# A change to a kernel

A Trainium2 kernel in raw Bass. Each change is traced through the code before it is run; then its result is given, and at the end why.

## The inputs

The reference program's inputs, by name, type and shape:

~~~text
x: float32 [8, 512, 512]
ctx_1024: float32 [8, 77, 512]
mask_BxSxS2_ik1: int32 [8, 512, 77]
L0_attn_w_qkv: float32 [512, 1536]
L0_attn_w_out: float32 [512, 512]
L0_xattn_W_q: float32 [512, 512]
L0_xattn_b_q: float32 [512]
L0_xattn_W_k: float32 [512, 512]
L0_xattn_b_k: float32 [512]
L0_xattn_W_v: float32 [512, 512]
L0_xattn_b_v: float32 [512]
L0_xattn_W_o: float32 [512, 512]
L0_xattn_b_o: float32 [512]
L0_ffn_kernel: float32 [512, 512]
L0_ffn_bias: float32 [512]
L0_ffn_a: float32 [512, 16]
L0_ffn_b: float32 [16, 512]
~~~

## The kernel

This version passes the check below. Parts that the changes do not touch are left out, as marked.

~~~python
from contextlib import ExitStack
import numpy as np
import concourse.bass as bass
from concourse import mybir
F32 = mybir.dt.float32
F32R = mybir.dt.float32r
I32 = mybir.dt.int32
ALU = mybir.AluOpType
ACT = mybir.ActivationFunctionType
AX = mybir.AxisListType
P = 128
B, S, D = 8, 512, 512
NT = S // P
NC = D // P
MIX_HEADS, MIX_HD = 8, 64
PAIRS = 2
XH, XHD = 16, 32
KEYS = 77
GROUPS = D // P
GH = XH // GROUPS
GK = GH * KEYS
KC = [(0, 103), (103, 103), (206, 102)]
# ... lines 23 to 27 left out
def nth(batch, per_batch, index):
    return batch * per_batch + (index + 1)
def two_back(batch, per_batch, index):
    return batch * per_batch + max(index - 1, 0)
def wait_reuse(eng, sem, value):
    if not isinstance(value, int) or value > 0:
        eng.wait_ge(sem, value)
# ... lines 35 to 45 left out
def prepare_mixing(nc, w_qkv, w_out, dft_forward, dft_inverse, ident, w_spec, w_back):
    with ExitStack() as ctx:
        sb = lambda n, s, d=F32: ctx.enter_context(nc.sbuf_tensor(n, s, d))
        sem = lambda n: ctx.enter_context(nc.semaphore(n))
# ... lines 50 to 54 left out
        turned = [ctx.enter_context(nc.psum_tensor(f"turned{n}", [P, NC, P], F32)) for n in range(2)]
# ... lines 56 to 122 left out
def mix_tokens(nc, x, x1_dram, ident, sigma, w_spec, w_back, half_power):
    with ExitStack() as ctx:
        sb = lambda n, s, d=F32: ctx.enter_context(nc.sbuf_tensor(n, s, d))
        ps = lambda n, s: ctx.enter_context(nc.psum_tensor(n, s, F32))
        sem = lambda n: ctx.enter_context(nc.semaphore(n))
# ... lines 128 to 167 left out
        def _(sp):
# ... lines 169 to 172 left out
            def finish(i):
                wait_reuse(sp, r_added, nth(i - 1, NT, NT - 1))
                sp.dma_start(x_res[:], x[i].rearrange("(t p) d -> p t d", p=P)).then_inc(xres_loaded, 16)
                for t in range(NT):
                    sp.wait_ge(x1_ready, nth(i, NT, t))
                    sp.dma_start(x1_dram[i, t * P:(t + 1) * P, :], x1_sb[:, t % 2, :]).then_inc(x1_stored[t % 2], 16)
# ... lines 179 to 190 left out
            for n in range(2):
                sp.wait_ge(x1_stored[n], 16 * B * NT // 2)
        @block.tensor
        def _(pe):
# ... lines 195 to 203 left out
            def project(i, half, s, p, h):
                bank, filled, free, done = {
# ... lines 206 to 215 left out
                split_matmuls(nc, bank[h][:], pieces).then_inc(filled, 1)
# ... lines 217 to 224 left out
            def step(i, half, has_next, has_last):
# ... lines 226 to 252 left out
        def _(act):
# ... lines 254 to 265 left out
            def step(i, half, has_next, has_last):
                copy_v(i, 0, 0)
                copy_v(i, 0, 1)
                if has_next:
                    for c in range(NC):
                        split_x(i + 1, 1 - half, c)
                copy_v(i, 1, 0)
                copy_v(i, 1, 1)
                for p in range(PAIRS):
                    for h in range(2):
                        split_vals(i, p, h)
# ... lines 277 to 280 left out
        def _(pool):
            def root(i, t):
                pool.wait_ge(var_eps, nth(i, NT, t))
                wait_reuse(pool, x1_ready, two_back(i, NT, t))
                nc.gpsimd.tensor_tensor(rstd[:, t % 2:t % 2 + 1], ve[:, t % 2:t % 2 + 1], half_power[:],
                                        ALU.pow).then_inc(rstd_ready, 1)
            def sum_vals(i, p, h):
# ... lines 288 to 290 left out
                nc.gpsimd.tensor_tensor(vals[:, h, :], qs[:, 2 * h, :], qs[:, 2 * h + 1, :],
                                        ALU.subtract if h else ALU.add).then_inc(vals_summed, 1)
# ... lines 293 to 297 left out
            def step(i, half, has_next, has_last):
                if has_last:
                    root(i - 1, 0)
                sum_vals(i, 0, 0)
                if has_last:
                    root(i - 1, 1)
                sum_vals(i, 0, 1)
                if has_last:
                    root(i - 1, 2)
                    root(i - 1, 3)
                remainder(i, 0, 0)
                remainder(i, 0, 1)
                sum_vals(i, 1, 0)
                sum_vals(i, 1, 1)
                remainder(i, 1, 0)
                remainder(i, 1, 1)
# ... lines 314 to 317 left out
        def _(dve):
# ... lines 319 to 333 left out
            def scan(i, p):
# ... lines 335 to 338 left out
                nc.vector.tensor_tensor_scan(state[:, 1, :], kv[:, 1, :], kv[:, 3, :], 0.0, ALU.add,
                                             ALU.add).then_inc(scanned, 1)
# ... lines 341 to 351 left out
            def add_residual(i, t):
# ... lines 353 to 357 left out
                nc.vector.tensor_tensor(r_sb[:, k, :], out_ps[:], x_res[:, t, :], ALU.add).then_inc(r_added, 1)
# ... lines 359 to 365 left out
                nc.vector.tensor_scalar(ve[:, k:k + 1], mv[:, k, 1:2], EPS, None, ALU.add).then_inc(var_eps, 1)
# ... lines 367 to 372 left out
            def step(i, half, has_next, has_last):
                def turned(c):
# ... lines 375 to 406 left out
def build_mixing(nc, x, w_qkv, w_out, dft_forward, dft_inverse, ident_dram, sign_dram, x1_dram):
    with ExitStack() as ctx:
        sb = lambda n, s, d=F32: ctx.enter_context(nc.sbuf_tensor(n, s, d))
# ... lines 410 to 429 left out
def prepare_attention(nc, ins, ident, w_q, w_o, w_ffn, k_dram, v_dram, bias_v):
# ... lines 431 to 433 left out
    with ExitStack() as ctx:
        sb = lambda n, s, d=F32: ctx.enter_context(nc.sbuf_tensor(n, s, d))
        ps = lambda n, s: ctx.enter_context(nc.psum_tensor(n, s, F32))
        sem = lambda n: ctx.enter_context(nc.semaphore(n))
# ... lines 438 to 446 left out
        top, top_all = sb("top", [P, 1]), sb("top_all", [P, 1])
# ... lines 448 to 450 left out
        turned = [ps(f"turned_b{n}", [P, NC * P]) for n in range(2)]
        prod = [ps(f"prod_b{n}", [P, D]) for n in range(2)]
        ctx_loaded, kv_loaded, qo_loaded, ffn_loaded = sem("ctx_loaded"), sem("kv_loaded"), sem("qo_loaded"), sem("ffn_loaded")
        turned_ready, turned_copied = sem("turned_b"), sem("turned_b_copied")
        prod_ready, prod_used = sem("prod_b"), sem("prod_b_used")
        k_biased, k_hi_ready, k_lo_ready = sem("k_biased"), sem("k_hi_ready"), sem("k_lo_ready")
        v_hi_ready, v_lo_ready = sem("v_hi_ready"), sem("v_lo_ready")
        stored = [sem(f"kv_stored{n}") for n in range(2)]
        w_hi_ready = sem("w_hi_ready")
        top_ready, top_spread, scale_ready, per_ready = sem("top_ready"), sem("top_spread"), sem("scale_ready"), sem("per_ready")
        quantized, merged_ready, merged_hi, merged_lo = sem("quantized"), sem("merged_ready"), sem("merged_hi"), sem("merged_lo")
# ... lines 462 to 531 left out
        def _(act):
            at, size = tiles[NC]
            for c in range(NC):
                act.wait_ge(turned_ready, 2 * c + 1)
                nc.scalar.activation(ctxT[:, c, 0:at], turned[c % 2][:], ACT.Copy).then_inc(turned_copied, 1)
# ... lines 537 to 539 left out
            nc.scalar.activation(aT[:], turned[0][0:RANK, :], ACT.Copy).then_inc(turned_copied, 1)
# ... lines 541 to 556 left out
        def _(pool):
            pool.wait_ge(top_ready, 1)
            nc.gpsimd.partition_all_reduce(top_all[:], top[:], P, bass.bass_isa.ReduceOp.max).then_inc(top_spread, 1)
# ... lines 560 to 565 left out
        def _(dve):
# ... lines 567 to 569 left out
            for n in range(NKEY):
# ... lines 571 to 575 left out
                nc.vector.tensor_scalar(k_val[:, n % 2, :], prod[n % 2][:, 0:half_rows], bias_k[:, c:c + 1],
                                        float(XHD) ** -0.5, ALU.add, ALU.mult).then_inc(k_biased, 1)
# ... lines 578 to 593 left out
            nc.vector.tensor_scalar(quant[:], raw_f[:], per_scale[:], ROUND_MAGIC, ALU.mult, ALU.add).then_inc(quantized, 1)
# ... lines 595 to 599 left out
            for c in range(NC):
                n = NKEY + NVAL + c
                dve.wait_ge(prod_ready, n + 1)
                wait_reuse(dve, merged_lo, c - 1)
                nc.vector.tensor_tensor(merged[:, c % 2, :], prod[n % 2][:], quant[:, c, :], ALU.add).then_inc(merged_ready, 1)
                dve.wait_ge(merged_ready, c + 1)
                dve.sem_inc(prod_used, 1)
# ... lines 607 to 621 stand in the diff
        return self.before + (self.at[use] + 1)
    def freed(self, use):
        return self.before + (self.at[use] - 1)
def attend(nc, ins, out, x1_dram, k_dram, v_dram, ident, half_power, w_q, w_o, w_ffn, bias_q, bias_v, bias_o, bias_f):
    with ExitStack() as ctx:
        sb = lambda n, s, d=F32: ctx.enter_context(nc.sbuf_tensor(n, s, d))
        ps = lambda n, s: ctx.enter_context(nc.psum_tensor(n, s, F32))
        sem = lambda n: ctx.enter_context(nc.semaphore(n))
        pair = lambda n, s: [sb(f"{n}_hi", s, F32R), sb(f"{n}_lo", s, F32R)]
        x1 = sb("x1", [P, NT, D])
        mask = sb("mask", [P, NT, KEYS], I32)
        hidden = sb("hidden", [P, NT, KEYS], I32)
        masked = sb("masked", [P, KEYS])
        k_block, v_block = pair("k_block", [P, GROUPS, GK]), pair("v_block", [KC[0][1], len(KC), GROUPS, P])
# ... lines 636 to 642 stand in the diff
        y, x2, res2, y_out = sb("y", [P, 2, D]), sb("x2", [P, 2, D]), sb("res2", [P, 2, D]), sb("y_out", [P, 2, D])
        stats, mv = sb("stats", [P, 2, 6]), sb("mv", [P, 2, 2])
        ve, rstd = sb("ve", [P, 2]), sb("rstd", [P, 2])
        score_ps = ps("score_ps", [P, GROUPS, 512])
# ... lines 647 to 653 stand in the diff
        scored, hid, topped, exped, totalled, normed = (sem("scored"), sem("hid"), sem("topped"), sem("exped"),
                                                       sem("per_total_ready"), sem("normed"))
        turned, turned_hi, turned_lo = sem("turned_p"), sem("pT_hi_ready"), sem("pT_lo_ready")
        added, stat_done, stat_seen, aggr_done = sem("y_added"), sem("stat_done"), sem("stat_seen"), sem("aggr_done")
        var_eps, rstd_ready, x2_ready, y_ready = sem("var_eps_b"), sem("rstd_b"), sem("x2_ready"), sem("y_ready")
# ... lines 659 to 669 stand in the diff
        @block.sync
        def _(sp):
            def load_mask(i):
# ... lines 673 to 681 stand in the diff
                    src = k_dram[part].rearrange("(g j d) r -> j d g r", j=GH, d=XHD)
                    for j in range(GH):
                        sp.dma_start(k_block[part][j * XHD:(j + 1) * XHD, :, j * KEYS:(j + 1) * KEYS].bitcast(F32),
                                     src[j][:, :, bass.ds(i * KEYS, KEYS)]).then_inc(k_loaded, 16)
            def load_values(i):
                wait_reuse(sp, oT_hi, i * NC)
                for part in range(2):
                    src = v_dram[part].rearrange("r (g j d) -> r g j d", g=GROUPS, j=GH)
                    for j, c, row, key, n in v_pieces():
                        sp.dma_start(v_block[part][row:row + n, c, :, j * XHD:(j + 1) * XHD].bitcast(F32),
                                     src[bass.ds(i * KEYS + key, n)][:, :, j, :]).then_inc(v_loaded, 16)
# ... lines 693 to 725 stand in the diff
        def _(pe):
            def turn_x1(i, s, c):
                if c == 0:
                    pe.wait_ge(x1_loaded, nth(i, 1, 0) * 16)
                use = f"X{c}"
                wait_reuse(pe, freed, s.freed(use))
                for t in range(NT):
                    last = nc.tensor.transpose(shared_ps[s.bank(use)][:, t * P:(t + 1) * P],
                                               x1[:, t, c * P:(c + 1) * P], ident[:])
                last.then_inc(filled, 1)
            def project_q(i, s, c):
                use = f"Q{c}"
                if c == 0:
                    pe.wait_ge(x1T_hi, nth(i, NC, NC - 1))
                    pe.wait_ge(freed, s.filled("X3"))
                wait_reuse(pe, freed, s.freed(use))
                pieces = [([w[:, k, c * P:(c + 1) * P] for w in w_q], [x[:, k, :] for x in x1T]) for k in range(NC)]
                split_matmuls(nc, shared_ps[s.bank(use)][:], pieces).then_inc(filled, 1)
            def score(i, s, t, h):
# ... lines 745 to 751 stand in the diff
                    last = split_matmuls(nc, score_ps[:, g, 0:GK],
                                         [([q[:, g, tok] for q in qT], [k[:, g, :] for k in k_block])])
                last.then_inc(scored, 1)
            def turn_probs(i, t, c):
                if c == 0:
                    pe.wait_ge(normed, nth(i, NT * 2, 2 * t + 1))
                wait_reuse(pe, turned_lo, i * NT * 3 + (t * 3 + c - 1))
                at, size = KC[c]
                n = (t * 3 + c) % 2
                for g in range(GROUPS):
# ... lines 762 to 767 stand in the diff
                    pe.wait_ge(v_loaded, nth(i, 1, 0) * (16 * 2 * len(list(v_pieces()))))
                    pe.wait_ge(turned_lo, nth(i, NT * 3, NT * 3 - 1))
                    pe.wait_ge(turned_hi, nth(i, NT * 3, NT * 3 - 1))
                wait_reuse(pe, freed, s.freed(use))
                pieces = [([v[0:size, c, g, :] for v in v_block], [p[0:size, c, g, :] for p in pT])
                          for c, (_, size) in enumerate(KC)]
                split_matmuls(nc, shared_ps[s.bank(use)][:], pieces).then_inc(filled, 1)
            def project_o(i, s, t):
# ... lines 776 to 782 stand in the diff
                split_matmuls(nc, shared_ps[s.bank(use)][:], pieces).then_inc(filled, 1)
            def turn_x2(i, s, t):
                use = f"T{t}"
                pe.wait_ge(x2_ready, nth(i - 1, NT, t))
                wait_reuse(pe, freed, s.freed(use))
                for c in range(NC):
                    last = nc.tensor.transpose(shared_ps[s.bank(use)][:, c * P:(c + 1) * P],
                                               x2[:, t % 2, c * P:(c + 1) * P], ident[:])
                last.then_inc(filled, 1)
            def project_f(i, s, t):
                use = f"F{t}"
                pe.wait_ge(x2T_hi, nth(i - 1, NT, t))
                pe.wait_ge(freed, s.filled(f"T{t}"))
# ... lines 796 to 850 stand in the diff
            def split_x1(i, s, c):
                use = f"X{c}"
                act.wait_ge(filled, s.filled(use))
                nc.scalar.activation(x1T[0][:, c, :], shared_ps[s.bank(use)][:], ACT.Copy).then_inc(x1T_hi, 1)
            def split_q(i, s, c):
                use = f"Q{c}"
# ... lines 857 to 872 stand in the diff
                size = KC[c][1]
                nc.scalar.activation(pT[0][0:size, c, :, t * P:(t + 1) * P], turn_ps[(t * 3 + c) % 2][0:size, :, :],
                                     ACT.Copy).then_inc(turned_hi, 1)
            def split_o(i, s, g):
                use = f"V{g}"
                act.wait_ge(filled, s.filled(use))
                nc.scalar.activation(oT[0][:, g, :], shared_ps[s.bank(use)][:], ACT.Identity,
                                     bias=bias_v[:, g:g + 1]).then_inc(oT_hi, 1)
            def split_x2(i, s, t):
                use = f"T{t}"
# ... lines 883 to 920 stand in the diff
            def root(i, use):
                n = LN.index(use) % 2
                pool.wait_ge(var_eps, ln_count(i, use))
                nc.gpsimd.tensor_tensor(rstd[:, n:n + 1], ve[:, n:n + 1], half_power[:], ALU.pow).then_inc(rstd_ready, 1)
            def normalize_probs(i, t, h):
                pool.wait_ge(totalled, nth(i, NT, t))
                pool.wait_ge(exped, nth(i, NT * XH, t * XH + XH - 1))
                heads = XH // 2
# ... lines 929 to 980 stand in the diff
            nc.vector.memset(masked[:], MASKED).then_inc(masked_set, 1)
            for tile in (*k_block, *v_block):
                nc.vector.memset(tile[:].bitcast(F32), 0.0).then_inc(blocks_cleared, 1)
            dve.wait_ge(masked_set, 1)
            def remainder(s, use, hi_ready, count, hi, lo, psum):
                dve.wait_ge(hi_ready, count)
                nc.vector.tensor_tensor(lo, psum, hi.bitcast(F32), ALU.subtract).then_inc(freed, 1)
            def split_x1(i, s, c):
                remainder(s, f"X{c}", x1T_hi, nth(i, NC, c), x1T[0][:, c, :], x1T[1][:, c, :],
                          shared_ps[s.bank(f"X{c}")][:])
            def biased_remainder(hi_ready, count, hi, lo, psum, bias):
                dve.wait_ge(hi_ready, count)
                nc.vector.scalar_tensor_tensor(out=lo, in0=psum, scalar=bias, in1=hi.bitcast(F32), op0=ALU.add,
                                               op1=ALU.subtract).then_inc(freed, 1)
            def split_q(i, s, c):
                biased_remainder(q_hi, nth(i, NC, c), qT[0][:, c, :], qT[1][:, c, :], shared_ps[s.bank(f"Q{c}")][:],
                                 bias_q[:, c:c + 1])
            def split_o(i, s, g):
                biased_remainder(oT_hi, nth(i, NC, g), oT[0][:, g, :], oT[1][:, g, :], shared_ps[s.bank(f"V{g}")][:],
                                 bias_v[:, g:g + 1])
            def split_x2(i, s, t):
                remainder(s, f"T{t}", x2T_hi, nth(i - 1, NT, t), x2T[0][:], x2T[1][:],
                          shared_ps[s.bank(f"T{t}")][:].rearrange("p (c n) -> p c n", c=NC))
            def split_probs(i, t, c):
                size = KC[c][1]
                dve.wait_ge(turned_hi, nth(i, NT * 3, 3 * t + c))
                tok = slice(t * P, (t + 1) * P)
                nc.vector.tensor_tensor(pT[1][0:size, c, :, tok], turn_ps[(t * 3 + c) % 2][0:size, :, :],
                                        pT[0][0:size, c, :, tok].bitcast(F32), ALU.subtract).then_inc(turned_lo, 1)
            def find_hidden(i):
                dve.wait_ge(mask_loaded, nth(i, 1, 0) * 16)
                wait_reuse(dve, hid, i * NT * 2)
                nc.vector.tensor_scalar(hidden[:], mask[:], 0.0, None, ALU.is_equal).then_inc(hidden_ready, 1)
            def softmax_top(i, t, h):
# ... lines 1015 to 1022 left out
                wait_reuse(dve, exped, i * NT * XH + (t - 1) * XH)
                nc.vector.tensor_reduce(top[:, t % 2, h * 8:(h + 1) * 8].rearrange("p (g j) -> p g j", j=GH), s4, AX.X,
                                        ALU.max, negate=True).then_inc(topped, 1)
            def invert_totals(i, t):
                dve.wait_ge(exped, nth(i, NT * XH, t * XH + XH - 1))
                wait_reuse(dve, normed, i * NT * 2 + 2 * (t - 1))
                nc.vector.reciprocal(per_total[:, t % 2, :], total[:, t % 2, :]).then_inc(totalled, 1)
            def add(i, s, use, residual, res_ready, res_count):
                n = LN.index(use) % 2
                dve.wait_ge(filled, s.filled(use))
# ... lines 1033 to 1035 left out
                else:
                    before = LN[LN.index(use) - 2]
                    dve.wait_ge(x2_ready if before[0] == "O" else y_ready, nth(i - 1, NT, int(before[1])))
                nc.vector.tensor_tensor(y[:, n, :], shared_ps[s.bank(use)][:], residual, ALU.add).then_inc(added, 1)
                dve.wait_ge(added, ln_count(i, use))
                dve.sem_inc(freed, 1)
                nc.vector.bn_stats(stats[:, n, :], y[:, n, :]).then_inc(stat_done, 1)
                dve.wait_ge(stat_done, ln_count(i, use))
                dve.sem_inc(stat_seen, 1)
                nc.vector.bn_aggr(mv[:, n, :], stats[:, n, :]).then_inc(aggr_done, 1)
                dve.wait_ge(aggr_done, ln_count(i, use))
                nc.vector.tensor_scalar(ve[:, n:n + 1], mv[:, n, 1:2], EPS, None, ALU.add).then_inc(var_eps, 1)
            def add_o(i, s, t):
                add(i, s, f"O{t}", res1[:, t, :], res1_ready, nth(i - 1, NT, t))
            def add_f(i, s, t):
                add(i, s, f"F{t}", res2[:, t % 2, :], res2_ready, nth(i - 1, NT, t))
            def normalize(i, use, target, ready):
                n = LN.index(use) % 2
                dve.wait_ge(rstd_ready, ln_count(i, use))
                nc.vector.tensor_scalar(target, y[:, n, :], mv[:, n, 0:1], rstd[:, n:n + 1], ALU.subtract,
                                        ALU.mult).then_inc(ready, 1)
            def normalize_o(i, t):
                wait_reuse(dve, res2_ready, two_back(i - 1, NT, t))
                wait_reuse(dve, x2T_hi, two_back(i - 1, NT, t))
                normalize(i, f"O{t}", x2[:, t % 2, :], x2_ready)
            def normalize_f(i, t):
                wait_reuse(dve, y_stored[t % 2], (i - 1) * 32 + 16 * (t // 2))
                normalize(i, f"F{t}", y_out[:, t % 2, :], y_ready)
# ... lines 1064 to 1131 stand in the diff
        sb = lambda n, s, d=F32: ctx.enter_context(nc.sbuf_tensor(n, s, d))
        ident, half_power = sb("ident_b", [P, P]), sb("half_power_b", [P, 1])
        bias_q, bias_v = sb("bias_q", [P, NC]), sb("bias_v", [P, NC])
        bias_o, bias_f = sb("bias_o", [P, D]), sb("bias_f", [P, D])
        w_q, w_o, w_ffn = ([sb(f"{w}_{k}", [P, NC, D], F32R) for k in ("hi", "lo")] for w in ("w_q", "w_o", "w_ffn"))
        k_dram = nc.dram_tensor("keys_split", (2, D, B * KEYS), F32).ap()
        v_dram = nc.dram_tensor("values_split", (2, B * KEYS, D), F32).ap()
        wide = lambda b: b.rearrange("(a n) -> a n", a=1).to_broadcast([P, D])
        rows = lambda b: b.rearrange("(c p) -> p c", p=P)
        load_constants(nc, ctx, [(ident, ident_dram), (bias_q, rows(ins["b_q"])), (bias_v, rows(ins["b_v"])),
                                 (bias_o, wide(ins["b_o"])), (bias_f, wide(ins["bias"]))], [(half_power, -0.5)], "b")
        prepare_attention(nc, ins, ident, w_q, w_o, w_ffn, k_dram, v_dram, bias_v)
        attend(nc, ins, out, x1_dram, k_dram, v_dram, ident, half_power, w_q, w_o, w_ffn, bias_q, bias_v, bias_o, bias_f)
def build(nc, ins, out):
    x1_dram = nc.dram_tensor("x1_between", (B, S, D), F32).ap()
    build_mixing(nc, ins["x"], ins["w_qkv"], ins["w_out"], ins["dft_forward"], ins["dft_inverse"], ins["identity"],
                 ins["product_sign"], x1_dram)
    build_attention(nc, ins, out, ins["identity"], x1_dram)
_INS = {"x": "x", "ctx": "ctx_1024", "mask": "mask_BxSxS2_ik1", "w_qkv": "L0_attn_w_qkv", "w_out": "L0_attn_w_out",
        "W_q": "L0_xattn_W_q", "b_q": "L0_xattn_b_q", "W_k": "L0_xattn_W_k", "b_k": "L0_xattn_b_k",
        "W_v": "L0_xattn_W_v", "b_v": "L0_xattn_b_v", "W_o": "L0_xattn_W_o", "b_o": "L0_xattn_b_o",
        "kernel": "L0_ffn_kernel", "bias": "L0_ffn_bias", "a": "L0_ffn_a", "b": "L0_ffn_b"}
# ... lines 1154 to 1186 left out
~~~

## The check

Each version is built for the chip and then run in the instruction-level simulator with its race detector on. The run must end, and the outputs must be finite and agree with the reference within bounds. A version can fail by a data race, a semaphore race, a deadlock, NaN or inf, wrong values, a read of memory that it has not written, or a refusal by the build. The simulator fills memory that was never written with NaN and refuses most reads of bytes that still belong to an earlier tile. The race detector takes semaphore waits and drains, with what follows from them, as order. Queue order serves between TensorE's matmuls and transposes, except in the row-tile case below; on another engine it does not order a compute instruction's write after an earlier compute instruction's read, whatever the distance. It also counts as data races, when nothing orders them, two engines on one PSUM bank and 32-partition quadrant, reads included; two matmuls from different row tiles of one tiling mode into one bank and quadrant; and two Pool instructions in which different Q7 cores both read or both write the same 16 partitions, the cores being counted from each operand's start partition. A wait on an engine's compute instruction covers its earlier compute instructions. Most reads of SBUF or PSUM bytes last written under another tensor's name are refused, padding included.

## Change 1, to the kernel above

~~~diff
--- before.py
+++ after.py
@@ -607,15 +607,20 @@
                 dve.wait_ge(merged_hi, c + 1)
                 nc.vector.tensor_tensor(w_ffn[1][:, c, :], merged[:, c % 2, :], w_ffn[0][:, c, :].bitcast(F32),
                                         ALU.subtract).then_inc(merged_lo, 1)
-FRONT, BACK = "XQV", "OTF"
-BANK_ORDER = ["X0", "X1", "X2", "X3", "O0", "Q0", "Q1", "Q2", "Q3", "O1", "T0", "O2", "F0", "T1",
-              "O3", "F1", "T2", "F2", "T3", "F3", "V0", "V1", "V2", "V3"]
+BACK, NEXT = "VOTF", "XQ"
+BANK_ORDER = ["V0", "V1", "V2", "V3", "O0", "O1", "T0", "O2", "F0", "T1", "O3", "F1", "T2",
+              "X0", "X1", "X2", "X3", "F2", "T3", "Q0", "Q1", "F3", "Q2", "Q3"]
 class Shared:
-    def __init__(self, i, front, back):
-        kinds = (FRONT if front else "") + (BACK if back else "")
+    def __init__(self, i, back, next_):
+        kinds = (BACK if back else "") + (NEXT if next_ else "")
         order = [u for u in BANK_ORDER if u[0] in kinds]
         self.at = {u: n for n, u in enumerate(order)}
-        self.before = 0 if isinstance(i, int) and i == 0 else i * len(BANK_ORDER) - len(BANK_ORDER) // 2
+        n_next = sum(u[0] in NEXT for u in BANK_ORDER)
+        n_back = len(BANK_ORDER) - n_next
+        if isinstance(i, int):
+            self.before = n_next * min(i + 1, B) + n_back * max(i - 1, 0)
+        else:
+            self.before = i * (n_next + n_back) - (n_back - n_next)
     def bank(self, use):
         return self.at[use] % 2
     def filled(self, use):
@@ -636,7 +641,7 @@
         qT, oT = pair("qT", [P, NC, S]), pair("oT", [P, NC, S])
         x2T = pair("x2T", [P, NC, P])
         pT = pair("pT", [P, len(KC), GROUPS, S])
-        x1T = [p[:, len(KC) - 1, :, :] for p in pT]
+        x1T = oT
         probs = sb("probs", [P, 2, XH * KEYS])
         top, total, per_total = sb("top_s", [P, 2, XH]), sb("total", [P, 2, XH]), sb("per_total", [P, 2, XH])
         res1 = sb("res1", [P, NT, D])
@@ -647,7 +652,7 @@
         turn_ps = [ps(f"turn_ps{n}", [P, GROUPS, P]) for n in range(2)]
         shared_ps = [ps(f"shared_ps{n}", [P, 512]) for n in range(2)]
         blocks_cleared, masked_set = sem("blocks_cleared"), sem("masked_set")
-        x1_loaded, mask_loaded, k_loaded, v_loaded = sem("x1_loaded"), sem("mask_loaded"), sem("k_loaded"), sem("v_loaded")
+        x1_loaded, res1_loaded, mask_loaded, k_loaded, v_loaded = sem("x1_loaded"), sem("res1_loaded"), sem("mask_loaded"), sem("k_loaded"), sem("v_loaded")
         hidden_ready, res1_ready, res2_ready = sem("hidden_ready"), sem("res1_ready"), sem("res2_ready")
         filled, freed = sem("shared_filled"), sem("shared_freed")
         x1T_hi, q_hi, oT_hi, x2T_hi = sem("x1T_hi_ready"), sem("q_hi_ready"), sem("oT_hi_ready"), sem("x2T_hi_ready")
@@ -659,11 +664,13 @@
         y_stored = [sem(f"y_stored{n}") for n in range(2)]
         block = ctx.enter_context(nc.Block())
         def steps(eng, step):
-            step(0, True, False)
-            step(1, True, True)
-            with eng.Fori(2, B) as i:
-                step(i, True, True)
-            step(B, False, True)
+            step(-1, False, False, True)
+            step(0, False, True, True)
+            step(1, True, True, True)
+            with eng.Fori(2, B - 1) as i:
+                step(i, True, True, True)
+            step(B - 1, True, True, False)
+            step(B, True, False, False)
         LN = ["O0", "O1", "O2", "F0", "O3", "F1", "F2", "F3"]
         def ln_count(i, use):
             return nth(i - 1, len(LN), LN.index(use))
@@ -673,9 +680,12 @@
                 wait_reuse(sp, hidden_ready, i)
                 sp.dma_start(mask[:], ins["mask"][i].rearrange("(t p) k -> p t k", p=P)).then_inc(mask_loaded, 16)
             def load_x1(i):
-                wait_reuse(sp, res1_ready, i * NT)
                 wait_reuse(sp, x1T_hi, i * NC)
                 sp.dma_start(x1[:], x1_dram[i].rearrange("(t p) d -> p t d", p=P)).then_inc(x1_loaded, 16)
+            def load_residual(i, reuse):
+                if reuse:
+                    sp.wait_ge(added, ln_count(i, "O3"))
+                sp.dma_start(res1[:], x1_dram[i].rearrange("(t p) d -> p t d", p=P)).then_inc(res1_loaded, 16)
             def load_keys(i):
                 wait_reuse(sp, scored, i * NT * 2)
                 for part in range(2):
@@ -693,33 +703,33 @@
             def store(i, t):
                 sp.wait_ge(y_ready, nth(i, NT, t))
                 sp.dma_start(out[i, t * P:(t + 1) * P, :], y_out[:, t % 2, :]).then_inc(y_stored[t % 2], 16)
+            load_x1(0)
             load_mask(0)
-            load_x1(0)
             sp.wait_ge(blocks_cleared, 4)
             load_keys(0)
-            load_values(0)
-            def step(i, load, back):
-                if load:
+            def step(i, back, front, next_):
+                if next_:
+                    load_x1(i + 1)
                     load_mask(i + 1)
+                if front:
+                    load_values(i)
                 if back:
                     store(i - 1, 0)
-                if load:
-                    load_x1(i + 1)
+                if next_:
+                    load_keys(i + 1)
                 if back:
                     store(i - 1, 1)
-                if load:
-                    load_keys(i + 1)
+                if front:
+                    load_residual(i, back)
                 if back:
                     store(i - 1, 2)
                     store(i - 1, 3)
-                if load:
-                    load_values(i + 1)
-            step(0, True, False)
-            step(1, True, True)
+            step(0, False, True, True)
+            step(1, True, True, True)
             with sp.Fori(2, B - 1) as i:
-                step(i, True, True)
-            step(B - 1, False, True)
-            step(B, False, True)
+                step(i, True, True, True)
+            step(B - 1, True, True, False)
+            step(B, True, False, False)
             for n in range(2):
                 sp.wait_ge(y_stored[n], 16 * B * NT // 2)
         @block.tensor
@@ -745,7 +755,7 @@
                 if t == 0 and h == 0:
                     pe.wait_ge(k_loaded, nth(i, 1, 0) * (16 * 2 * GH))
                     pe.wait_ge(q_hi, nth(i, NC, NC - 1))
-                    pe.wait_ge(freed, s.filled("Q3"))
+                    pe.wait_ge(freed, s.before)
                 wait_reuse(pe, exped, i * (NT * XH) + ((t - 1) * XH + (h + 1) * XH // 2))
                 tok = slice(t * P, (t + 1) * P)
                 for g in (2 * h, 2 * h + 1):
@@ -762,6 +772,9 @@
                     last = nc.tensor.transpose(turn_ps[n][0:size, g, :],
                                                probs[:, t % 2, g * GK + at:g * GK + at + size], ident[:])
                 last.then_inc(turned, 1)
+            def turn_tile(i, t):
+                for c in range(len(KC)):
+                    turn_probs(i, t, c)
             def weigh_values(i, s, g):
                 use = f"V{g}"
                 if g == 0:
@@ -776,7 +789,7 @@
                 use = f"O{t}"
                 if t == 0:
                     pe.wait_ge(oT_hi, nth(i - 1, NC, NC - 1))
-                    pe.wait_ge(freed, s.before)
+                    pe.wait_ge(freed, s.filled("V3"))
                 wait_reuse(pe, freed, s.freed(use))
                 tok = slice(t * P, (t + 1) * P)
                 pieces = [([o[:, k, tok] for o in oT], [w[:, k, :] for w in w_o]) for k in range(NC)]
@@ -796,55 +809,62 @@
                 wait_reuse(pe, freed, s.freed(use))
                 pieces = [([x[:, k, :] for x in x2T], [w[:, k, :] for w in w_ffn]) for k in range(NC)]
                 split_matmuls(nc, shared_ps[s.bank(use)][:], pieces).then_inc(filled, 1)
-            def step(i, front, back):
-                s = Shared(i, front, back)
-                if front:
-                    for c in range(NC):
-                        turn_x1(i, s, c)
-                if back:
-                    project_o(i, s, 0)
-                if front:
-                    for c in range(NC):
-                        project_q(i, s, c)
+            def step(i, back, front, next_):
+                s = Shared(i, back, next_)
+                if back:
+                    weigh_values(i - 1, s, 0)
+                if front:
                     score(i, s, 0, 0)
                     score(i, s, 0, 1)
                 if back:
-                    project_o(i, s, 1)
-                    turn_x2(i, s, 0)
+                    for g in range(1, GROUPS):
+                        weigh_values(i - 1, s, g)
                 if front:
                     score(i, s, 1, 0)
                     score(i, s, 1, 1)
                 if back:
+                    project_o(i, s, 0)
+                    project_o(i, s, 1)
+                if front:
+                    score(i, s, 2, 0)
+                    score(i, s, 2, 1)
+                if back:
+                    turn_x2(i, s, 0)
                     project_o(i, s, 2)
+                if front:
+                    turn_tile(i, 0)
+                if back:
                     project_f(i, s, 0)
                     turn_x2(i, s, 1)
                 if front:
-                    for c in range(3):
-                        turn_probs(i, 0, c)
-                    score(i, s, 2, 0)
-                    score(i, s, 2, 1)
+                    score(i, s, 3, 0)
+                    score(i, s, 3, 1)
                 if back:
                     project_o(i, s, 3)
+                if front:
+                    turn_tile(i, 1)
+                if back:
                     project_f(i, s, 1)
                     turn_x2(i, s, 2)
-                if front:
-                    for c in range(3):
-                        turn_probs(i, 1, c)
-                    score(i, s, 3, 0)
-                    score(i, s, 3, 1)
+                if next_:
+                    for c in range(NC):
+                        turn_x1(i + 1, s, c)
+                if front:
+                    turn_tile(i, 2)
                 if back:
                     project_f(i, s, 2)
                     turn_x2(i, s, 3)
-                if front:
-                    for c in range(3):
-                        turn_probs(i, 2, c)
+                if next_:
+                    project_q(i + 1, s, 0)
+                    project_q(i + 1, s, 1)
                 if back:
                     project_f(i, s, 3)
-                if front:
-                    for c in range(3):
-                        turn_probs(i, 3, c)
-                    for g in range(GROUPS):
-                        weigh_values(i, s, g)
+                if next_:
+                    project_q(i + 1, s, 2)
+                if front:
+                    turn_tile(i, 3)
+                if next_:
+                    project_q(i + 1, s, 3)
             steps(pe, step)
         @block.scalar
         def _(act):
@@ -857,16 +877,15 @@
                 act.wait_ge(filled, s.filled(use))
                 nc.scalar.activation(qT[0][:, c, :], shared_ps[s.bank(use)][:], ACT.Identity,
                                      bias=bias_q[:, c:c + 1]).then_inc(q_hi, 1)
-            def exponentials(i, t):
-                for j in range(XH):
-                    if j % (XH // 2) == 0:
-                        act.wait_ge(topped, nth(i, NT * 2, 2 * t + j // (XH // 2)))
-                    if j == 0:
-                        wait_reuse(act, turned, i * NT * 3 + (3 * (t - 1)))
-                        wait_reuse(act, totalled, i * NT + (t - 1))
-                    g, h = j // GH, j % GH
+            def exponentials(i, t, h):
+                act.wait_ge(topped, nth(i, NT * 2, 2 * t + h))
+                if h == 0:
+                    wait_reuse(act, turned, i * NT * 3 + (3 * (t - 1)))
+                    wait_reuse(act, totalled, i * NT + (t - 1))
+                for j in range(h * XH // 2, (h + 1) * XH // 2):
+                    g, k = j // GH, j % GH
                     nc.scalar.activation(probs[:, t % 2, j * KEYS:(j + 1) * KEYS],
-                                         score_ps[:, g, h * KEYS:(h + 1) * KEYS], ACT.Exp, bias=top[:, t % 2, j:j + 1],
+                                         score_ps[:, g, k * KEYS:(k + 1) * KEYS], ACT.Exp, bias=top[:, t % 2, j:j + 1],
                                          accum_out=total[:, t % 2, j:j + 1]).then_inc(exped, 1)
             def split_probs(i, t, c):
                 act.wait_ge(turned, nth(i, NT * 3, 3 * t + c))
@@ -883,38 +902,54 @@
                 act.wait_ge(filled, s.filled(use))
                 nc.scalar.activation(x2T[0][:], shared_ps[s.bank(use)][:].rearrange("p (c n) -> p c n", c=NC),
                                      ACT.Copy).then_inc(x2T_hi, 1)
-            def step(i, front, back):
-                s = Shared(i, front, back)
-                if front:
+            def split_tile(i, t):
+                for c in range(len(KC)):
+                    split_probs(i, t, c)
+            def step(i, back, front, next_):
+                s = Shared(i, back, next_)
+                if back:
+                    split_o(i - 1, s, 0)
+                    split_o(i - 1, s, 1)
+                if front:
+                    exponentials(i, 0, 0)
+                if back:
+                    split_o(i - 1, s, 2)
+                if front:
+                    exponentials(i, 0, 1)
+                if back:
+                    split_o(i - 1, s, 3)
+                if front:
+                    exponentials(i, 1, 0)
+                    exponentials(i, 1, 1)
+                if back:
+                    split_x2(i, s, 0)
+                if front:
+                    exponentials(i, 2, 0)
+                    split_tile(i, 0)
+                if back:
+                    split_x2(i, s, 1)
+                if front:
+                    exponentials(i, 2, 1)
+                    exponentials(i, 3, 0)
+                    split_tile(i, 1)
+                if back:
+                    split_x2(i, s, 2)
+                if front:
+                    exponentials(i, 3, 1)
+                if next_:
                     for c in range(NC):
-                        split_x1(i, s, c)
-                    for c in range(NC):
-                        split_q(i, s, c)
-                    exponentials(i, 0)
-                if back:
-                    split_x2(i, s, 0)
-                if front:
-                    exponentials(i, 1)
-                if back:
-                    split_x2(i, s, 1)
-                if front:
+                        split_x1(i + 1, s, c)
+                if front:
+                    split_tile(i, 2)
+                if back:
+                    split_x2(i, s, 3)
+                if next_:
                     for c in range(3):
-                        split_probs(i, 0, c)
-                    exponentials(i, 2)
-                if back:
-                    split_x2(i, s, 2)
-                if front:
-                    for c in range(3):
-                        split_probs(i, 1, c)
-                    exponentials(i, 3)
-                if back:
-                    split_x2(i, s, 3)
-                if front:
-                    for t in (2, 3):
-                        for c in range(3):
-                            split_probs(i, t, c)
-                    for g in range(GROUPS):
-                        split_o(i, s, g)
+                        split_q(i + 1, s, c)
+                if front:
+                    split_tile(i, 3)
+                if next_:
+                    split_q(i + 1, s, 3)
             steps(act, step)
         @block.gpsimd
         def _(pool):
@@ -929,52 +964,46 @@
                 p = probs[:, t % 2, h * heads * KEYS:(h + 1) * heads * KEYS].rearrange("p (j k) -> p j k", j=heads)
                 nc.gpsimd.tensor_tensor(p, p, per_total[:, t % 2, h * heads:(h + 1) * heads].unsqueeze(2)
                                         .to_broadcast([P, heads, KEYS]), ALU.mult).then_inc(normed, 1)
-            def bias_residual(i, t, back):
+            def bias_residual(i, t):
                 if t == 0:
-                    pool.wait_ge(x1_loaded, nth(i, 1, 0) * 16)
-                if back:
-                    pool.wait_ge(added, ln_count(i, f"O{t}"))
-                nc.gpsimd.tensor_tensor(res1[:, t, :], x1[:, t, :], bias_o[:], ALU.add).then_inc(res1_ready, 1)
+                    pool.wait_ge(res1_loaded, nth(i, 1, 0) * 16)
+                nc.gpsimd.tensor_tensor(res1[:, t, :], res1[:, t, :], bias_o[:], ALU.add).then_inc(res1_ready, 1)
             def bias_x2(i, t):
                 pool.wait_ge(x2_ready, nth(i - 1, NT, t))
                 if t >= 2:
                     pool.wait_ge(added, ln_count(i, f"F{t - 2}"))
                 nc.gpsimd.tensor_tensor(res2[:, t % 2, :], x2[:, t % 2, :], bias_f[:], ALU.add).then_inc(res2_ready, 1)
-            def step(i, front, back):
-                if back:
+            def normalize_tile(i, t):
+                normalize_probs(i, t, 0)
+                normalize_probs(i, t, 1)
+            def step(i, back, front, next_):
+                if back:
+                    for t in range(NT):
+                        bias_residual(i - 1, t)
                     root(i, "O0")
+                if front:
+                    normalize_tile(i, 0)
+                if back:
+                    root(i, "O1")
                     bias_x2(i, 0)
-                if front:
-                    bias_residual(i, 0, back)
-                if back:
-                    root(i, "O1")
+                    root(i, "O2")
+                if front:
+                    normalize_tile(i, 1)
+                if back:
                     bias_x2(i, 1)
-                if front:
-                    normalize_probs(i, 0, 0)
-                    normalize_probs(i, 0, 1)
-                    bias_residual(i, 1, back)
-                if back:
-                    root(i, "O2")
                     root(i, "F0")
+                    root(i, "O3")
                     bias_x2(i, 2)
                 if front:
-                    normalize_probs(i, 1, 0)
-                    normalize_probs(i, 1, 1)
-                    bias_residual(i, 2, back)
-                if back:
-                    root(i, "O3")
+                    normalize_tile(i, 2)
+                if back:
                     root(i, "F1")
                     bias_x2(i, 3)
                 if front:
-                    bias_residual(i, 3, back)
-                    normalize_probs(i, 2, 0)
-                    normalize_probs(i, 2, 1)
+                    normalize_tile(i, 3)
                 if back:
                     root(i, "F2")
                     root(i, "F3")
-                if front:
-                    normalize_probs(i, 3, 0)
-                    normalize_probs(i, 3, 1)
             steps(pool, step)
         @block.vector
         def _(dve):
@@ -1064,68 +1093,76 @@
             def top_both(i, t):
                 softmax_top(i, t, 0)
                 softmax_top(i, t, 1)
-            def step(i, front, back):
-                s = Shared(i, front, back)
+            def split_tile(i, t):
+                for c in range(len(KC)):
+                    split_probs(i, t, c)
+            def step(i, back, front, next_):
+                s = Shared(i, back, next_)
                 if front:
                     find_hidden(i)
-                    for c in range(NC):
-                        split_x1(i, s, c)
-                if back:
-                    add_o(i, s, 0)
-                if front:
-                    split_q(i, s, 0)
-                    split_q(i, s, 1)
-                if back:
-                    normalize_o(i, 0)
-                if front:
-                    split_q(i, s, 2)
-                    split_q(i, s, 3)
+                if back:
+                    split_o(i - 1, s, 0)
+                if front:
                     top_both(i, 0)
                 if back:
-                    add_o(i, s, 1)
-                    split_x2(i, s, 0)
-                    normalize_o(i, 1)
+                    for g in range(1, GROUPS):
+                        split_o(i - 1, s, g)
                 if front:
                     invert_totals(i, 0)
                     top_both(i, 1)
                 if back:
+                    add_o(i, s, 0)
+                    add_o(i, s, 1)
+                    normalize_o(i, 0)
+                if front:
+                    invert_totals(i, 1)
+                    top_both(i, 2)
+                if back:
+                    normalize_o(i, 1)
+                    split_x2(i, s, 0)
                     add_o(i, s, 2)
+                if front:
+                    split_tile(i, 0)
+                if back:
                     add_f(i, s, 0)
                     normalize_o(i, 2)
                     split_x2(i, s, 1)
                     normalize_f(i, 0)
                 if front:
-                    for c in range(3):
-                        split_probs(i, 0, c)
-                    invert_totals(i, 1)
-                    top_both(i, 2)
+                    invert_totals(i, 2)
+                    top_both(i, 3)
                 if back:
                     add_o(i, s, 3)
+                if front:
+                    split_tile(i, 1)
+                if back:
                     add_f(i, s, 1)
                     normalize_o(i, 3)
                     split_x2(i, s, 2)
                     normalize_f(i, 1)
-                if front:
-                    for c in range(3):
-                        split_probs(i, 1, c)
-                    invert_totals(i, 2)
-                    top_both(i, 3)
+                if next_:
+                    for c in range(NC):
+                        split_x1(i + 1, s, c)
+                if front:
+                    invert_totals(i, 3)
+                    split_tile(i, 2)
                 if back:
                     add_f(i, s, 2)
                     split_x2(i, s, 3)
                     normalize_f(i, 2)
-                if front:
-                    for c in range(3):
-                        split_probs(i, 2, c)
-                    invert_totals(i, 3)
+                if next_:
+                    split_q(i + 1, s, 0)
+                    split_q(i + 1, s, 1)
                 if back:
                     add_f(i, s, 3)
+                if next_:
+                    split_q(i + 1, s, 2)
+                if back:
                     normalize_f(i, 3)
                 if front:
-                    for c in range(3):
-                        split_probs(i, 3, c)
-                    for g in range(GROUPS):
-                        split_o(i, s, g)
+                    split_tile(i, 3)
+                if next_:
+                    split_q(i + 1, s, 3)
             steps(dve, step)
 def build_attention(nc, ins, out, ident_dram, x1_dram):
     with ExitStack() as ctx:
~~~

### Trace

1. Hunks in order.
- `Shared`: new `BANK_ORDER`, kinds split into `BACK` = VOTF and `NEXT` = XQ, and a new `before`. It governs `filled`, `freed` and the two `shared_ps` banks.
- `x1T = oT` replaces a view of `pT`.
- New semaphore `res1_loaded`.
- `steps` gains a trip -1, takes three flags, and peels B-1.
- SP: `load_residual` is new. `load_x1` loses its `res1_ready` wait. `load_values` moves one step later.
- PE: `score` waits for `s.before`, `project_o` for `V3`, `turn_tile` is added, and the order is new.
- ACT: `exponentials` is split by half, and the order is new.
- Pool: `bias_residual` works in place on `res1`, and the order is new.
- DVE: new order.

2. Does `before` count correctly? `n_next` is 8 and `n_back` is 16.
- Trip -1: 8·0 + 0 = 0, with 8 uses.
- Trip 0: 8, with 8 uses.
- Trip 1: 16, with 24 uses.
- Trip 2: 40, and the loop formula gives 24·2 - 8 = 40.
- Trip 7: 64 + 96 = 160 = 24·7 - 8, with 16 uses.
- Trip 8: 64 + 112 = 176.

All the counts chain, and every step has an even number of uses, so bank parity holds across steps.

3. Do PE and DVE follow `BANK_ORDER`? PE issues V0, V1-3, O0, O1, T0, O2, F0, T1, O3, F1, T2, X0-3, F2, T3, Q0, Q1, F3, Q2, Q3. DVE frees in that same sequence (`normalize_*` calls free nothing). `freed(use)` equals `before + at - 1`, which is the release of the use two places earlier. The bank protocol therefore agrees.

4. Is `oT` safe as `x1T`? ACT's `split_x1(i + 1)` overwrites `oT[0]` after `filled` for X0. PE issues X0 after O3, and per the Trainium skill's TensorE page matmuls complete in program order, so the `project_o` reads are over. DVE's reads of `oT[0]` in `split_o` precede O0 through `pe.wait_ge(freed, s.filled("V3"))`. In the other direction, `split_o(i - 1)` follows V0, which follows `project_q`, and that waits for `s.filled("X3")`. The overlay closes both ways.

5. Is `res1` safe? `load_residual(0, False)` is the first writer. At step 1 it waits for `added` ≥ ln_count(1, "O3") = 5, after the reads by O0 to O3. Pool waits for `res1_loaded` at 16·i before its in-place add, and DVE waits for `res1_ready`. There is no open end here.

6. Are the SP waits reachable? `load_x1(1)` needs `x1T_hi` ≥ 4, met by trip -1. `load_mask(1)` needs `hidden_ready` ≥ 1, met at the start of DVE's step 0. `load_values(0)` has nothing to wait for. None of these waits depends on a later SP item.

7. Next, the ACT order within step 0, with only `front` and `next_` true. The calls are `exponentials(0, 0, 0)`, `(0, 0, 1)`, `(0, 1, 0)`, `(0, 1, 1)`, `(0, 2, 0)`, then `split_tile(0, 0)`. Tiles 0 and 1: `wait_reuse(act, turned, ...)` gets -3 and 0, both skipped, and `totalled` gets -1 and 0, also skipped. `topped` arrives from `top_both` on DVE. PE's `score` for tile 1 needs `exped` ≥ 8 and 16, and for tile 2 needs 24 and 32; the exponentials of tiles 0 and 1 give 32. So ACT reaches `exponentials(0, 2, 0)`.

8. What does `exponentials(0, 2, 0)` wait for? With t = 2 and h = 0, the line `wait_reuse(act, turned, i * NT * 3 + (3 * (t - 1)))` asks for `turned` ≥ 3. Slot `t % 2` = 0 of `probs` still holds tile 0, so all three of its transposed pieces must be done.

Who raises `turned`? Only `last.then_inc(turned, 1)` in `turn_probs`, once per piece. `turn_tile(0, 0)` on PE runs c = 0, 1, 2, each with `wait_reuse(pe, turned_lo, i * NT * 3 + (t * 3 + c - 1))`:
- c = 0: -1, skipped.
- c = 1: 0, skipped.
- c = 2: `turned_lo` ≥ 1.

So `turned` reaches 2, and the third piece needs `turned_lo` at 1.

9. Who gives `turned_lo` = 1? DVE's `split_probs(0, 0, 0)`, after `dve.wait_ge(turned_hi, nth(i, NT * 3, 3 * t + c))`, that is `turned_hi` ≥ 1. `turned_hi` is raised by ACT's `split_probs(0, 0, 0)`, which is inside `split_tile(0, 0)`, and that stands after `exponentials(0, 2, 0)` in ACT's stream.

The cycle is: ACT's wait for `turned` ≥ 3; PE's c = 2 wait for `turned_lo` ≥ 1; DVE's wait for `turned_hi` ≥ 1; ACT's `split_tile(0, 0)`, behind the first wait. ACT's queue is strict FIFO per the Trainium skill's PSUM page, and a semaphore wait in its stream holds what follows. No other printed line raises any of the three semaphores.

10. Could the old order have had the same cycle? It ran `split_probs(i, 0, c)` for all three c before `exponentials(i, 2)`. After the first remainder PE could do c = 2, so `turned` reached 3 before ACT asked for it. The change moved the first half of tile 2 ahead of those splits. Tile 3 repeats the fault: `exponentials(i, 3, 0)` precedes `split_tile(i, 1)` and asks for `turned` ≥ 6, while PE's (1, 2) piece needs `turned_lo` ≥ 4.

11. Does anything precede this stop? Pool's `normalize_tile(0, 0)` needs `totalled` ≥ 1 and `exped` ≥ 16, both met, so PE does reach the c = 2 piece. Step -1 runs X0-3 and Q0-3 with `freed` counts from 0. `score(0, s, 0, 0)` waits for `freed` ≥ 8, reached by the last `split_q`. No read of unwritten bytes appears: `oT` is written by `split_x1` before `project_q`. Operand shapes of `x1T` stay [P, 4, 512], and SBUF grows by no new tensor. `res1` in place is an SBUF operand, legal on Pool.

12. Weighing: the bank counts, the `oT` overlay and the `res1` reload all close. The certain fault is the three-engine cycle in the first front step, independent of timing: ACT waits for `turned` at 3 while PE is limited to 2 until ACT itself moves on. The forecast is that the run hangs in step 0 of the attention phase, with no output of the block produced.

Verdict before the run: it deadlocks (chance of passing: 2 in 100).

### Result

The version deadlocked.

~~~text
DeadlockException: Deadlock detected!
simulate(): machine quiescent with 40 timeline(s) still parked — deadlock:
  core 0 I-3679: parked on SemWait { wait: SyncWait { sync_type: semaphore, id: 175, ant_name: Some("scored"), wait_mode: sem_ge_imm, wait_value: Some(8), wait_reg: None }, receive_overhead_ns: 0 }
  core 0 I-4070: parked on SemWait { wait: SyncWait { sync_type: semaphore, id: 183, ant_name: Some("pT_lo_ready"), wait_mode: sem_ge_imm, wait_value: Some(1), wait_reg: None }, receive_overhead_ns: 29 }
~~~

## Trying a fix

Steps 8 and 9 found this fault, and step 10 its twin in tile 3. `pT_lo_ready` at 1 is PE's wait on `turned_lo` in `turn_probs(0, 0, 2)`. `scored` at 8 is SP's `load_keys(1)`, a bystander: PE cannot reach `score(0, s, 3, 0)`. ACT must split tiles 0 and 1 first.

~~~diff
--- before.py
+++ after.py
@@ -925,12 +925,12 @@
                     split_x2(i, s, 0)
                 if front:
+                    split_tile(i, 0)
                     exponentials(i, 2, 0)
-                    split_tile(i, 0)
                 if back:
                     split_x2(i, s, 1)
                 if front:
                     exponentials(i, 2, 1)
+                    split_tile(i, 1)
                     exponentials(i, 3, 0)
-                    split_tile(i, 1)
                 if back:
                     split_x2(i, s, 2)
~~~

ACT now splits tile 0 before asking for `turned` at 3 and tile 1 before asking for 6, so DVE can raise `turned_lo` and PE can finish each tile. PE needs only `exped` at 40 and 48 before `score` of tile 3, which tile 2 supplies ahead of `split_tile(i, 1)`. No count changes. The full steps with `back` also trace through without a cycle. The remaining risk is a race or value fault that the stop hid, or one in a left-out line. Chance of passing: 88 in 100.

The patched version passed the check.

The run confirms that the reordered ACT calls end the deadlock and that no race or wrong value lay behind it; the patched version was not run on a chip. The patch cures the fault. It gives up the lead of `exponentials(i, 2, 0)` and `exponentials(i, 3, 0)` over the splits of tiles 0 and 1, and keeps the rest of the change. Neither move was run alone, so the need for the second rests on the trace.

## Why change 1 failed

The code's own waits decide this case: a wait in an engine's stream cannot be met by work that stands behind it. The passing kernel was protected because ACT ran the three `split_probs(i, 0, c)` before `exponentials(i, 2)`, and those of tile 1 before `exponentials(i, 3)`. The Trainium skill's page on debugging hangs lists an unsatisfiable set of semaphore waits as a cause, so a chip would hang too (not run).

The trace in hindsight. The forecast of a deadlock was right, and steps 8 and 9 decided it. Step 6 passed over `load_keys(1)`, the other printed wait, which is only a victim. The tile 3 fault of step 10 recounts: `turned` 6 wanted, 5 reachable, `turned_lo` 4 needed. The failing run never ended step 0 and so left the bank counts and the `oT` overlay of later steps untested. The patched version ran through them and passed. No deciding step rested on left-out lines.

To carry over. When an engine's calls are reordered, check each wait that the move puts ahead of other work of that engine, such as one that frees a double-buffered slot. Walk the semaphores it needs round the other engines: if its count can be reached only after work that the same engine issues later, the order deadlocks.
